# A change to a kernel

A Trainium2 kernel in raw Bass. Each change is traced through the code before it is run; then its result is given, and at the end why.

## The inputs

The reference program's inputs, by name, type and shape:

~~~text
x: float32 [2, 64, 96, 96]
L0_conv_n1_g: float32 [64]
L0_conv_n1_b: float32 [64]
L0_conv_w3: float32 [64, 1, 3, 3]
L0_conv_b3: float32 [64]
L0_conv_w5: float32 [64, 1, 5, 5]
L0_conv_b5: float32 [64]
L0_conv_w7: float32 [64, 1, 7, 7]
L0_conv_b7: float32 [64]
L0_conv_gate_w: float32 [64, 64]
L0_conv_gate_b: float32 [64]
L0_conv_proj_w: float32 [64, 64]
L0_conv_proj_b: float32 [64]
L0_conv_n2_g: float32 [64]
L0_conv_n2_b: float32 [64]
L0_conv_q_w: float32 [64, 64]
L0_conv_q_b: float32 [64]
L0_conv_k_w: float32 [64, 64]
L0_conv_k_b: float32 [64]
L0_conv_v_w: float32 [64, 64]
L0_conv_v_b: float32 [64]
~~~

## The kernel

This version passes the check below. Parts that the changes do not touch are left out, as marked.

~~~python
from contextlib import ExitStack
import numpy as np
import concourse.bass as bass
from concourse import mybir
F32 = mybir.dt.float32
F16 = mybir.dt.float16
ALU = mybir.AluOpType
ACT = mybir.ActivationFunctionType
AX = mybir.AxisListType
RMAX = bass.bass_isa.ReduceOp.max
B, C, H, W = 2, 64, 96, 96
P = 128
N = H * W
HR = H // 2
NHALF = HR * W
PAD = 3
XR = HR + 2 * PAD
HW_ = W + 2 * PAD
EPS = 1e-5
CH = 512
HCH = CH // 2
NCH = NHALF // CH
NBLK = N // CH
NPAIR = N // (2 * P)
NQT = CH // P
# ... lines 26 to 40 stand in the diff
PE_TAPS = TAPS - DVE_TAPS - POOL_TAPS
FIRST_ADD = 5
CROWS = 4
BAND = -(-HR * 5 // 9)
CCH = HR // CROWS
QK_TOP = 2.0 ** 14
ONE = 2.0 ** 14
M_ROW = 1.0 / (ONE * 64)
def program(nc, x, per_channel, gate_w, proj_w, q_w, k_w, v_w, out):
    with ExitStack() as ctx:
        def sb(name, shape, dt=F32):
            return ctx.enter_context(nc.sbuf_tensor(name, shape, dt))
        def sem(name):
            return ctx.enter_context(nc.semaphore(name))
        def flat(t):
            return t.rearrange("p a b -> p (a b)")
        x1_dram = nc.dram_tensor("x1_scratch", (B, C, N), F32, kind="Internal").ap()
        ident = sb("ident", [P, P])
        ident16 = sb("ident16", [P, P], F16)
        ones = sb("ones", [P, P])
        prm = sb("prm", [P, N_PRM])
        G1, B1, G2, B2, B3, B5, B7, GB, PB, VB, QB, KB = range(12)
        w3s = prm[:, 12:21]
        w5s = prm[:, 21:46]
        wc = prm[:, 46:95]
        bsum = sb("bsum", [P, 1])
# ... lines 67 to 71 left out
        hp = sb("hp", [P, XR, HW_])
# ... lines 73 to 86 left out
        QS = sb("QS", [P, 2, 3, CH], F16)
        QM = sb("QM", [P, 2, CH], F16)
        E = sb("E", [P, NSLOT, 2, CH])
        mxp = sb("mxp", [P, NQT, NCH])
        m4 = sb("m4", [P, NQT])
        negm = sb("negm", [P, NQT, P], F16)
        accA = sb("accA", [P, 2, CH])
# ... lines 94 to 102 stand in the diff
        V = x1[:].rearrange("p (h t c) -> p h t c", h=2, c=C)
        T = E[:, 0:2, :, :].rearrange("p a b c -> p (a b) c")
        gs = E[:, 2:4, :, :].rearrange("p a b c -> p (a b) c")
        prod = flat(QQ[:]).bitcast(F32).rearrange("p (h n) -> p h n", h=2)
        wnat = flat(E[:, 3, :, :])[:, 0:5 * P].rearrange("p (a b) -> p a b", a=5)
        diag = flat(KK[:])[:, 0:2 * PE_TAPS * P].bitcast(F32).rearrange("p (a b) -> p a b", b=P)
        QH, QL, KH, KL = QQ[:, 0, :], QQ[:, 1, :], KK[:, 0, :], KK[:, 1, :]
        ps = ctx.enter_context(nc.psum_tensor("ps", [P, 8, CH], F32))
        S_BANK, MX_BANK, ACC_BANK, SUM_BANK = 0, 4, 6, 7
# ... lines 112 to 127 left out
        m4_done = sem("m4_done")
        norm_done = sem("norm_done")
# ... lines 130 to 156 left out
        hi_ready = sem("hi_ready")
        lo_ready = sem("lo_ready")
        qs_in = [sem("qs_in0"), sem("qs_in1")]
# ... lines 160 to 167 stand in the diff
        mx_free = sem("mx_free")
        nm_ready = sem("nm_ready")
        mb_ready = sem("mb_ready")
        m_ready = sem("m_ready")
        s_ready = sem("s_ready")
        e_ready = sem("e_ready")
        pv_free = sem("pv_free")
        adda_free = sem("adda_free")
        addb_free = sem("addb_free")
# ... lines 177 to 184 stand in the diff
        o_ready = sem("o_ready")
        o_stored = [sem("o_stored0"), sem("o_stored1")]
        MAT_LOADS = [(w, i, h) for w, i in ((gate_w, WG), (proj_w, WP), (v_w, WV), (q_w, WQ), (k_w, WK))
                     for h in (0, 1)]
        QK_CHUNKS = [(0, 0)] + [(1, c) for c in range(NCH)] + [(0, c) for c in range(1, NCH)]
        def taps(t):
            dy, dx = divmod(t, 7)
            return dy, dx
        def window(t, r0, rows):
            dy, dx = taps(t)
            return hp[:, r0 + dy:r0 + dy + rows, dx:dx + W]
        def blk(b, j):
# ... lines 197 to 217 stand in the diff
        @block.sync
        def _(sp):
            def load_x(b):
                for band, (lo, hi) in enumerate(((0, PAD + BAND), (PAD + BAND, XR))):
                    for h in (0, 1):
                        a, z = max(lo, PAD * (1 - h)), min(hi, XR - PAD * h)
                        r = a - PAD + HR * h
                        sp.dma_start(xs[C * h:C * h + C, a:z, :], x[b, :, r:r + z - a, :]).then_inc(x_ready[band], 16)
            for par in (0, 1):
                sp.sem_inc(o_stored[par], 32)
            load_x(0)
            sp.dma_start(prm[:], per_channel[:, :]).then_inc(prm_in, 16)
            sp.wait_ge(const_ready, 2)
            for w, i, h in MAT_LOADS:
                sp.dma_start(wnat[C * h:C * h + C, i, C * h:C * h + C], w[:, :]).then_inc(mat_in, 16)
# ... lines 233 to 237 left out
            def stage_max_queries(at, half):
                for h in (0, 1):
                    sp.dma_start(QM[C * h:C * h + C, half, :], QH[C * half:C * half + C, bass.ds(at, CH)]
                                 ).then_inc(qm_in[half], 16)
# ... lines 242 to 249 left out
            def attend(b, i, par, store, queries=True, max_queries=True):
                n = blk(b, 2 * i + par)
                here, after, before = i * CH, (i + 1) * CH, (i - 1) * CH
                if not isinstance(i, int):
                    here, after, before = sp.snap(here), sp.snap(after), sp.snap(before)
                if queries:
                    if not (b == 0 and par == 0 and isinstance(i, int) and i == 0):
                        sp.wait_ge(s_ready, NPAIR * n)
                    stage_queries(after if par else here, 1 - par)
                if max_queries:
                    sp.wait_ge(mx_ready, NVIS * (n + 1))
                    stage_max_queries(after, par)
                if not (b == 0 and isinstance(i, int) and i == 0):
                    sp.wait_ge(o_ready, n)
                for h in (1, 0):
                    sp.dma_start(xst[C * h:C * h + C, par, :], x1_dram[b, :, pixels(here, par, h)]
                                 ).then_inc(xst_ready[par], 16)
                if store:
                    store_out(b, i - 1, before, par)
# ... lines 269 to 273 left out
            for b in range(B):
# ... lines 275 to 277 left out
                for h in (0, 1):
                    sp.dma_start(x1_dram[b, :, h * NHALF:(h + 1) * NHALF], x1[C * h:C * h + C, :]).then_inc(x1_stored, 16)
# ... lines 280 to 292 left out
            for par in (0, 1):
                sp.wait_ge(o_stored[par], 32 * (B * NBLK // 2 + 1))
        @block.gpsimd
        def _(pool):
            nc.gpsimd.memset(ident[:], 0.0).then_inc(pool_step, 1)
            nc.gpsimd.memset(ones[:], 1.0).then_inc(const_ready, 1)
            nc.gpsimd.memset(flat(wnat), 0.0).then_inc(const_ready, 1)
            pool.wait_ge(pool_step, 1)
            nc.gpsimd.affine_select(out=ident[:], in_=ident[:], compare_op=ALU.not_equal, fill=1.0, base=0,
                                    pattern=[[-1, P]], channel_multiplier=1).then_inc(const_ready, 1)
# ... lines 303 to 309 stand in the diff
                    if k > 1:
                        pool.wait_ge(prod_added, 2 * (k - 2) + h + 1)
                    at = x1[:, h * (NHALF // 2):(h + 1) * (NHALF // 2)]
# ... lines 313 to 351 stand in the diff
                    at = f[:, c * CH:(c + 1) * CH]
                    nc.gpsimd.tensor_tensor(at, at, gs[:, c % 3, :], ALU.mult).then_inc(fg_ready, 1)
                pool.wait_ge(hmax_ready, b + 1)
                nc.gpsimd.partition_all_reduce(bnd[:, 1:2], bnd[:, 0:1], P, RMAX).then_inc(hmax_all, 1)
                for c, (which, chunk) in enumerate(QK_CHUNKS):
                    n = 2 * NCH * b + c
                    cols = slice(chunk * CH, (chunk + 1) * CH)
                    hi, lo = ((QH, QL), (KH, KL))[which]
                    pool.wait_ge(t_ready, n + 1)
                    pool.wait_ge(hi_ready, n + 1)
# ... lines 362 to 425 stand in the diff
                                             scale=wc[:, TAPS - PE_TAPS + t:TAPS - PE_TAPS + t + 1])
                a.then_inc(diag_ready, 1)
# ... lines 428 to 433 left out
            def pad_half(b, h):
                act.wait_ge(aff_ready, 2 * b + 1)
                rows, ch = ((PAD, XR), (0, HR + PAD))[h], slice(C * h, C * h + C)
                nc.scalar.activation(hp[ch, rows[0]:rows[1], PAD:PAD + W], xs[ch, rows[0]:rows[1], :], ACT.Identity,
                                     bias=aff[ch, 1:2], scale=aff[ch, 0:1]).then_inc(hp_act, 1)
# ... lines 439 to 451 left out
            for b in range(B):
# ... lines 453 to 464 left out
                nc.scalar.activation(f[:, 0:H_ACT * CH], x1[:, 0:H_ACT * CH], ACT.Identity, bias=aff[:, 3:4],
                                     scale=aff[:, 2:3]).then_inc(h_act, 1)
                act.wait_ge(scale_ready, b + 1)
                for c, (which, chunk) in enumerate(QK_CHUNKS):
# ... lines 469 to 473 left out
                    nc.scalar.activation(T[:, c % 4, :], ps[:, c % 3, :], ACT.Identity,
                                         bias=plus, scale=by).then_inc(t_ready, 1)
                    nc.scalar.activation((QH, KH)[which][:, chunk * CH:(chunk + 1) * CH], ps[:, c % 3, :], ACT.Identity,
                                         bias=plus, scale=by).then_inc(hi_ready, 1)
# ... lines 478 to 480 left out
                for g in range(NCH):
                    act.wait_ge(v_ps, NCH * b + g + 1)
                    for h in (0, 1):
                        a = nc.scalar.activation(V[:, h, NQT * g:NQT * g + NQT, :], ps[:, ACC_BANK + g % 2, :].rearrange(
                            "p (t h c) -> p h t c", t=NQT, h=2)[:, h], ACT.Copy)
                    a.then_inc(v_out, 1)
                    if b + 1 < B and g in (2, 5):
# ... lines 488 to 508 stand in the diff
            def chain(ins):
# ... lines 510 to 516 stand in the diff
            dve.wait_ge(const_ready, 3)
            nc.vector.tensor_copy(ident16[:], ident[:]).then_inc(const_ready, 1)
            def joint_kernel():
                dve.wait_ge(prm_in, 16)
                for k, src in ((5, w5s), (3, w3s)):
# ... lines 522 to 525 left out
                nc.vector.tensor_tensor(bsum[:], bsum[:], prm[:, B7:B7 + 1], ALU.add).then_inc(wc_ready, 1)
            def weight_norms():
                dve.wait_ge(wt_ps, 1)
                nc.vector.tensor_copy(flat(wT[:, 0:4, :]), ps[:, 4, :])
                nc.vector.tensor_copy(wT[:, 4, :], ps[:, 5, 0:P]).then_inc(wt_ready, 1)
                for k in (0, 1):
                    nc.vector.tensor_reduce(wstat[:, k:k + 1], wnat[:, WQ + k, :], AX.X, ALU.add,
                                            apply_absolute_value=True)
                    last = nc.vector.tensor_reduce(wstat[:, 2 + k:3 + k], prm[:, QB + k:QB + k + 1], AX.X, ALU.max,
                                                   apply_absolute_value=True)
                last.then_inc(wstat_ready, 1)
            def norm(b, second, gamma, beta, col):
# ... lines 538 to 542 left out
                nc.vector.tensor_tensor(dev[:, 1:2], dev[:, 0:1], dev[:, 0:1], ALU.mult).then_inc(st_in, 1)
# ... lines 544 to 546 left out
                nc.vector.tensor_scalar(var[:, 0:1], tot[:, 1:2], EPS, None, ALU.add).then_inc(var_ready, 1)
                dve.wait_ge(root_ready, 2 * b + second + 1)
                chain(nc.vector.reciprocal(tot[:, 1:2], var[:, 1:2]))
                chain(nc.vector.tensor_tensor(var[:, 2:3], tot[:, 1:2], tot[:, 1:2], ALU.mult))
                chain(nc.vector.tensor_tensor(var[:, 2:3], var[:, 2:3], var[:, 0:1], ALU.mult))
                chain(nc.vector.tensor_scalar(var[:, 2:3], var[:, 2:3], -0.5, 1.5, ALU.mult, ALU.add))
                chain(nc.vector.tensor_tensor(tot[:, 1:2], tot[:, 1:2], var[:, 2:3], ALU.mult))
                chain(nc.vector.tensor_tensor(aff[:, col:col + 1], prm[:, gamma:gamma + 1], tot[:, 1:2], ALU.mult))
# ... lines 555 to 624 stand in the diff
                if (c + 1) * CH > BAND * W >= c * CH:
                    dve.wait_ge(x_ready[1], 32 * (b + 1))
                nc.vector.bn_stats(bn[:, c, :], x_in[:, c * CH:(c + 1) * CH]).then_inc(bn_done, 1)
            def pad():
# ... lines 629 to 631 left out
                nc.vector.tensor_scalar(hp[C:P, 0:HR + PAD, PAD:PAD + W], xs[C:P, 0:HR + PAD, :], aff[C:P, 0:1],
                                        aff[C:P, 1:2], ALU.mult, ALU.add).then_inc(hp_dve, 1)
                dve.wait_ge(hp_act, 1)
                dve.wait_ge(hp_dve, 1)
            def add_chunk(c):
                dve.wait_ge(cps_ready, c + 1)
                at = f[:, c * CROWS * W:(c + 1) * CROWS * W]
                nc.vector.tensor_tensor(at, at, ps[:, c % 4, 0:CROWS * W], ALU.add).then_inc(cps_out, 1)
# ... lines 640 to 645 left out
            for b in range(B):
# ... lines 647 to 687 left out
                nc.vector.scalar_tensor_tensor(out=bnd[:, 0:1], in0=bnd[:, 0:1], scalar=aff_abs[:, 0:1],
                                               in1=aff_abs[:, 1:2], op0=ALU.mult, op1=ALU.add).then_inc(hmax_ready, 1)
                nc.vector.tensor_scalar(f[:, H_ACT * CH:], x1[:, H_ACT * CH:], aff[:, 2:3], aff[:, 3:4], ALU.mult,
                                        ALU.add).then_inc(h_dve, 1)
# ... lines 692 to 699 left out
                nc.vector.tensor_scalar(bnd[:, 6:7], bnd[:, 6:7], C ** -0.5, None, ALU.mult).then_inc(scale_ready, 1)
                if b + 1 < B:
                    for c in range(NCH):
                        x_stats(b + 1, c)
                for c in range(NVIS):
# ... lines 705 to 722 stand in the diff
                pe.wait_ge(mat_in, 16 * len(MAT_LOADS))
                for i in range(5):
                    a = nc.tensor.transpose(ps[:, 4 + i // 4, (i % 4) * P:(i % 4 + 1) * P], wnat[:, i, :], ident[:])
                a.then_inc(wt_ps, 1)
            def stats(n):
                pe.wait_ge(st_in, n + 1)
                nc.tensor.matmul(ps[:, STAT_BANK, 0:2], ones[:], mv[:], start=True, stop=True).then_inc(st_ps, 1)
                pe.wait_ge(st_in, n + 2)
                nc.tensor.matmul(ps[:, STAT_BANK, 2:3], ones[:], dev[:, 1:2], start=True, stop=True).then_inc(st_ps, 1)
            def scores(par, p, peers):
                if peers is not None:
                    pe.wait_ge(e_ready, peers + 1)
                keys = slice(p * P, (p + 1) * P)
                for k, (of, part) in enumerate(((KH[:, keys], 0), (KL[:, keys], 0), (KH[:, keys], 1), (one16[:], 2))):
                    for t in (0, 1):
                        rows = slice(C * t, C * t + C)
                        a = nc.tensor.matmul(ps[:, S_BANK + 2 * (p % 2) + t, :], of[rows], QS[rows, par, part, :],
                                             start=(k == 0), stop=(k == 3))
                a.then_inc(s_ready, 1)
            def weigh(par, p, n):
                pe.wait_ge(e_ready, n + 2)
                for t in (0, 1):
                    a = nc.tensor.matmul(ps[C * t:C * t + C, ACC_BANK, :], V[:, t, p, :], E[:, slot_of(par, p), t, :],
                                         start=(p == 0), stop=(p == NPAIR - 1), skip_group_check=True)
                a.then_inc(pv_free, 1)
            def max_scores(half, qt, kc, m):
                pe.wait_ge(mx_free, m + 1)
                for t in (0, 1):
                    rows = slice(C * t, C * t + C)
# ... lines 752 to 805 stand in the diff
            pe.wait_ge(hp_dve, 1)
            for c in range(CCH):
# ... lines 808 to 816 left out
            for b in range(B):
                if b:
                    pe.wait_ge(e_ready, pair0(b, 0) + 1)
                def gate(c):
# ... lines 821 to 823 left out
                    if c >= 3:
                        pe.wait_ge(sig_ready, n - 2)
# ... lines 826 to 836 stand in the diff
                        gate(c + 2)
                    pe.wait_ge(fg_ready, n + 1)
                    if c >= 2:
                        pe.wait_ge(x1_ready, n - 1)
                    nc.tensor.matmul(ps[:, PROJ_BANK + c % 2, :], wT[:, WP, :], f[:, c * CH:(c + 1) * CH], start=True,
# ... lines 842 to 844 left out
                def block0_maxima(c):
                    kc, qt = divmod(c, NQT)
                    if c == 0:
                        pe.wait_ge(o_ready, NBLK * b + 1)
                        pe.wait_ge(qm_in[0], 32 * (NCH * b + 1))
                    if qt == 0:
                        pe.wait_ge(hi_ready, 2 * NCH * b + kc + 2)
                    max_scores(0, qt, kc, NVIS * blk(b, 0) + c)
                done = 0
# ... lines 854 to 868 left out
                for g in range(NCH):
                    if g >= 2:
                        pe.wait_ge(v_out, NCH * b + g - 1)
                    for q in range(max(each, NQT)):
                        if q < each and done < NVIS:
                            block0_maxima(done)
                            done += 1
                        if q < NQT:
                            t = NQT * g + q
                            a = nc.tensor.matmul(ps[:, ACC_BANK + g % 2, q * P:(q + 1) * P],
# ... lines 879 to 885 stand in the diff
                pe.wait_ge(v_out, NCH * (b + 1))
                pe.wait_ge(m_ready, blk(b, 0) + 1)
                pe.wait_ge(lo_ready, 2 * NCH * (b + 1))
# ... lines 889 to 899 stand in the diff
    nc = bacc.Bacc("TRN2", target_bir_lowering=False, num_devices=1)
    raw = {n.removeprefix("L0_conv_"): np.asarray(a) for n, a in inputs.items()}
    both = ("n1_g", "n1_b", "n2_g", "n2_b", "b3", "b5", "b7", "gate_b", "proj_b", "v_b", "q_b", "k_b")
    columns = [np.tile(raw[n], 2)[:, None] for n in both]
    columns += [np.tile(raw[n].reshape(C, -1), (2, 1)) for n in ("w3", "w5", "w7")]
# ... lines 905 to 907 left out
    for name, a in given.items():
        arrays[f"in_{name}"] = a = np.ascontiguousarray(a)
        args.append(nc.dram_tensor(f"in_{name}", a.shape, mybir.dt.from_np(a.dtype), kind="ExternalInput").ap())
# ... lines 911 to 914 left out
~~~

## The check

Each version is built for the chip and then run in the instruction-level simulator with its race detector on. The run must end, and the outputs must be finite and agree with the reference within bounds. A version can fail by a data race, a semaphore race, a deadlock, NaN or inf, wrong values, a read of memory that it has not written, or a refusal by the build. The simulator fills memory that was never written with NaN and refuses most reads of bytes that still belong to an earlier tile. The race detector takes semaphore waits and drains, with what follows from them, as order. Queue order serves between TensorE's matmuls and transposes, except in the row-tile case below; on another engine it does not order a compute instruction's write after an earlier compute instruction's read, whatever the distance. It also counts as data races, when nothing orders them, two engines on one PSUM bank and 32-partition quadrant, reads included; two matmuls from different row tiles of one tiling mode into one bank and quadrant; and two Pool instructions in which different Q7 cores both read or both write the same 16 partitions, the cores being counted from each operand's start partition. A wait on an engine's compute instruction covers its earlier compute instructions. Most reads of SBUF or PSUM bytes last written under another tensor's name are refused, padding included.

## Change 1, to the kernel above

~~~diff
--- before.py
+++ after.py
@@ -26,15 +26,24 @@
 NVIS = NQT * NCH
 GP = 4
 NG = NPAIR // GP
-STRIPS = 8
-SROWS = HR // STRIPS
 NSLOT = 8
 H_ACT = 4
 MX_FROM = 4
 MX_STATS = 2 * NCH - MX_FROM
 TAPS = 49
-TAP_AT = {5: (0, 2, 4, 5, 7), 7: (0, 1, 2, 3, 4, 5, 6)}
-NTAPPED = 7
+STRIPS = 8
+SROWS = HR // STRIPS
+NTAPPED = 5
+AHEAD = 4
+ROW_SUMS = 6
+RECS = 4
+LATE_TAPS, LATE_STRIPS = 7, STRIPS // 2
+POOL_UNITS = [(t, s) for t in range(1, TAPS - LATE_TAPS) for s in range(STRIPS)]
+EARLY_UNITS = len(POOL_UNITS)
+POOL_UNITS += [(t, s) for t in range(TAPS - LATE_TAPS, TAPS) for s in range(LATE_STRIPS, STRIPS)]
+DVE_UNITS = [(t, s) for t in range(TAPS - LATE_TAPS, TAPS) for s in range(LATE_STRIPS)]
+UNITS = [20] * (NBLK - 1)
+UNITS.append(len(POOL_UNITS) - sum(UNITS))
 N_PRM = 12 + 9 + 25 + TAPS
 DVE_TAPS = 22
 POOL_TAPS = 12
@@ -94,9 +103,10 @@
         accB = sb("accB", [P, CH])
         accS = sb("accS", [P, CH])
         tapped = sb("tapped", [P, NTAPPED, SROWS * W])
-        pvs = sb("pvs", [P, CH])
-        pvm = sb("pvm", [P, HCH])
+        pva = sb("pva", [P, HCH])
+        pvb = sb("pvb", [P, HCH])
         pvt = sb("pvt", [P, HCH])
+        rsum = sb("rsum", [P, HCH])
         rec = sb("rec", [P, HCH])
         xst = sb("xst", [P, 2, HCH])
         ot = sb("ot", [P, 2, HCH])
@@ -160,8 +170,8 @@
         qm_in = [sem("qm_in0"), sem("qm_in1")]
         f_filled = sem("f_filled")
         tap_made = sem("tap_made")
-        tap_taken = sem("tap_taken")
         tap_added = sem("tap_added")
+        late_added = sem("late_added")
         v_ps = sem("v_ps")
         v_out = sem("v_out")
         mx_ready = sem("mx_ready")
@@ -177,8 +187,8 @@
         accb_out = sem("accb_out")
         sum_ready = sem("sum_ready")
         rs_ready = sem("rs_ready")
-        rs_used = sem("rs_used")
-        pv_moved = sem("pv_moved")
+        rs_copied = sem("rs_copied")
+        rec_ready = sem("rec_ready")
         pv_summed = sem("pv_summed")
         acc_free = sem("acc_free")
         xst_ready = [sem("xst_ready0"), sem("xst_ready1")]
@@ -197,21 +207,11 @@
             return NBLK * b + j
         def slot_of(par, p):
             return (NPAIR * par + p) % NSLOT
-        HALF = STRIPS // 2
-        REST = [(dy, dx, s) for dx in (5, 6) for dy in range(7) for s in (0, HALF)]
-        REST = [REST[k:k + 7] for k in range(0, len(REST), 7)]
-        def convolving_blocks(engine, visit):
-            visit(0, 0, None, REST[0], 0)
-            done = HALF * 7
-            with engine.Fori(0, 7) as jj:
-                for par in (1, 0):
-                    taps = [(jj, dx, s) for dx in range(5) for s in ((HALF, 0)[par],)]
-                    visit(2 * jj + 2 - par, par, jj, taps, done + HALF * 5 * (2 * jj + 1 - par))
-            done += 7 * 2 * HALF * 5
-            for j, taps in zip(range(NBLK - 3, NBLK), REST[1:]):
-                visit(j, j % 2, None, taps, done)
-                done += HALF * 7
-            assert done == TAPS * STRIPS
+        def units_of(j, p):
+            first = sum(UNITS[:j])
+            return range(first + UNITS[j] * p // NPAIR, first + UNITS[j] * (p + 1) // NPAIR)
+        def strip_of(s):
+            return f[:, s * SROWS * W:(s + 1) * SROWS * W]
         def pair0(b, j):
             return NPAIR * blk(b, j)
         block = ctx.enter_context(nc.Block())
@@ -303,7 +303,6 @@
             nc.gpsimd.memset(flat(hp[:]), 0.0).then_inc(hp_zero, 1)
             nc.gpsimd.memset(one16[:], ONE).then_inc(const_ready, 1)
             nc.gpsimd.sem_inc(adda_free, NSLOT)
-            nc.gpsimd.sem_inc(tap_added, NTAPPED - 2)
             for k in range(1, POOL_TAPS):
                 for h in (0, 1):
                     pool.wait_ge(prod_ready, 2 * k + h + 1)
@@ -313,39 +312,46 @@
                     nc.gpsimd.tensor_tensor(at, at, prod[:, h, :], ALU.add).then_inc(prod_added, 1)
             pool.wait_ge(wstat_ready, 1)
             nc.gpsimd.partition_all_reduce(wmax[:], wstat[:], P, RMAX).then_inc(wmax_ready, 1)
-            def add_a(b, j, par, i):
-                n = pair0(b, j) + 2 * GP * i[0] + i[1]
-                pool.wait_ge(e_ready, n + 2)
-                pool.wait_ge(adda_free, NSLOT + n)
-                nc.gpsimd.tensor_tensor(accA[:, par, :], accA[:, par, :], E[:, slot_of(par, i[1]), 0, :], ALU.add
-                                        ).then_inc(adda_free, 1)
-            def first_a(b, j, par):
-                pool.wait_ge(e_ready, pair0(b, j) + 3)
-                nc.gpsimd.tensor_tensor(accA[:, par, :], E[:, slot_of(par, 0), 0, :], E[:, slot_of(par, 1), 0, :], ALU.add
-                                        ).then_inc(adda_free, 2)
-            def add_tap(strip, c, k):
-                pool.wait_ge(tap_made, k + 1)
-                pool.wait_ge(tap_added, NTAPPED - 2 + k)
-                pool.sem_inc(tap_taken, 1)
-                to = f[:, bass.ds(strip * (SROWS * W), SROWS * W)]
-                nc.gpsimd.tensor_tensor(to, to, tapped[:, c, :], ALU.add).then_inc(tap_added, 1)
-            def total(b, j, par):
-                pool.wait_ge(adda_free, NSLOT + pair0(b, j) + NPAIR)
-                pool.wait_ge(accb_out, blk(b, j) + 1)
-                pool.wait_ge(rs_ready, blk(b, j) + 1)
-                nc.gpsimd.tensor_tensor(accS[:], accA[:, par, :], accB[:], ALU.add).then_inc(sum_ready, 1)
-            def attend(b, j, par, first=False, taps=(), done=0):
-                first_a(b, j, par)
-                if not first:
-                    total(b, j - 1, 1 - par)
-                with pool.Fori(0, NG // 2) as gg:
-                    for p in range(2 * GP):
-                        add_a(b, j, par, (gg, p + 2))
-                        for c, (dy, dx, strip) in enumerate(taps):
-                            if TAP_AT[len(taps)][c] == p:
-                                add_tap(strip + gg, c, done + len(taps) * gg + c)
-                for p in range(2, GP):
-                    add_a(b, j, par, (NG // 2, p))
+            def add_a(n, p):
+                e = E[:, slot_of(n % 2, p), 0, :]
+                pool.wait_ge(e_ready, NPAIR * n + p + 2)
+                pool.wait_ge(adda_free, NSLOT + NPAIR * n + p)
+                nc.gpsimd.tensor_tensor(accA[:, n % 2, :], accA[:, n % 2, :], e, ALU.add).then_inc(adda_free, 1)
+            def first_a(n):
+                pool.wait_ge(e_ready, NPAIR * n + 3)
+                nc.gpsimd.tensor_tensor(accA[:, n % 2, :], E[:, slot_of(n % 2, 0), 0, :], E[:, slot_of(n % 2, 1), 0, :],
+                                        ALU.add).then_inc(adda_free, 2)
+            def add_tap(u):
+                pool.wait_ge(tap_made, u + 1)
+                if u >= STRIPS:
+                    pool.wait_ge(tap_added, u + 1 - LATE_STRIPS)
+                to = strip_of(POOL_UNITS[u][1])
+                nc.gpsimd.tensor_tensor(to, to, tapped[:, u % NTAPPED, :], ALU.add).then_inc(tap_added, 1)
+            def total(n):
+                pool.wait_ge(adda_free, NSLOT + NPAIR * (n + 1))
+                pool.wait_ge(accb_out, n + 1)
+                if n:
+                    pool.wait_ge(rs_ready, n)
+                nc.gpsimd.tensor_tensor(accS[:], accA[:, n % 2, :], accB[:], ALU.add).then_inc(sum_ready, 1)
+            def attend(b, j):
+                n = blk(b, j)
+                first_a(n)
+                if j:
+                    total(n - 1)
+                for p in range(2, NPAIR):
+                    add_a(n, p)
+                    if b + 1 < B:
+                        for u in units_of(j, p):
+                            add_tap(u)
+                    elif j and p == 12:
+                        pool.wait_ge(acc_free, 4 * n)
+                        if n > 1:
+                            pool.wait_ge(o_ready, n)
+                        nc.gpsimd.tensor_tensor(pvt[:], pva[:], pvb[:], ALU.add).then_inc(pv_summed, 1)
+                    elif j and p == 26:
+                        pool.wait_ge(rec_ready, RECS * n)
+                        pool.wait_ge(pv_summed, n)
+                        nc.gpsimd.tensor_tensor(pvt[:], pvt[:], rec[:], ALU.mult).then_inc(norm_done, 1)
             for b in range(B):
                 for c in range(NCH):
                     pool.wait_ge(sig_ready, NCH * b + c + 1)
@@ -362,64 +368,65 @@
                     nc.gpsimd.tensor_tensor(lo[:, cols], T[:, c % 4, :], hi[:, cols], ALU.subtract).then_inc(lo_ready, 1)
                 if b + 1 < B:
                     pool.wait_ge(f_filled, b + 1)
-                    convolving_blocks(pool, lambda j, par, jj, taps, done: attend(
-                        b, j, par, first=(jj is None and j == 0), taps=taps, done=done))
-                else:
-                    attend(b, 0, 0, first=True)
-                    with pool.Fori(0, (NBLK - 2) // 2) as jj:
-                        attend(b, 2 * jj + 1, 1)
-                        attend(b, 2 * jj + 2, 0)
-                    attend(b, NBLK - 1, 1)
-                total(b, NBLK - 1, 1)
+                for j in range(NBLK):
+                    attend(b, j)
+                total(blk(b, NBLK - 1))
         @block.scalar
         def _(act):
             act.sem_inc(e_ready, 1)
-            act.sem_inc(acc_free, 1)
-            def exponentials(b, j, par, i):
-                n = pair0(b, j) + 2 * GP * i[0] + i[1]
-                buf = i[1] % 2
-                act.wait_ge(s_ready, n + 1)
-                act.wait_ge(pv_free, n + 1)
-                act.wait_ge(adda_free, n + 1)
-                act.wait_ge(addb_free, n + 1)
-                nc.scalar.activation(flat(E[:, slot_of(par, i[1]), :, :]),
+            def exponentials(n, p):
+                m = NPAIR * n + p
+                buf = p % 2
+                act.wait_ge(s_ready, m + 1)
+                act.wait_ge(pv_free, m + 1)
+                act.wait_ge(adda_free, m + 1)
+                act.wait_ge(addb_free, m + 1)
+                nc.scalar.activation(flat(E[:, slot_of(n % 2, p), :, :]),
                                      flat(ps[:, S_BANK + 2 * buf:S_BANK + 2 * buf + 2, :]),
                                      ACT.Exp, scale=bnd[:, 6:7]).then_inc(e_ready, 1)
-            def move_pv(b, j):
-                act.wait_ge(pv_free, NSLOT + pair0(b, j) + NPAIR)
-                act.wait_ge(pv_summed, 2 * blk(b, j))
-                nc.scalar.activation(pvs[:], ps[:, ACC_BANK, :], ACT.Copy).then_inc(acc_free, 1)
-            def cross_pv(b, j):
-                act.wait_ge(acc_free, blk(b, j) + 2)
-                for h in (0, 1):
-                    nc.scalar.activation(pvm[C * h:C * h + C, :], pvs[C * (1 - h):C * (1 - h) + C, h * HCH:(h + 1) * HCH],
-                                         ACT.Copy).then_inc(pv_moved, 1)
-            def place_maxima(b, j, par):
-                act.wait_ge(mb_ready, blk(b, j) + 1)
-                nc.scalar.activation(QS[:, par, 2, :], ps[:, MX_BANK, :], ACT.Copy).then_inc(m_ready, 1)
-            def make_tap(dy, dx, strip, c, k):
-                act.wait_ge(tap_added, k + 1)
-                src = flat(hp[:])[:, bass.ds((strip * SROWS + dy) * HW_, SROWS * HW_)]
-                nc.scalar.activation(tapped[:, c, :].rearrange("p (y x) -> p y x", x=W),
-                                     src.rearrange("p (y x) -> p y x", x=HW_)[:, :, dx:dx + W], ACT.Copy,
-                                     scale=wc[:, bass.ds(7 * dy + dx, 1)]).then_inc(tap_made, 1)
-            def attend(b, j, par, first=False, last=False, taps=(), done=0):
-                exponentials(b, j, par, (0, 0))
-                exponentials(b, j, par, (0, 1))
-                if not first:
-                    move_pv(b, j - 1)
-                with act.Fori(0, NG // 2) as gg:
-                    for p in range(2 * GP):
-                        exponentials(b, j, par, (gg, p + 2))
-                        for c, (dy, dx, strip) in enumerate(taps):
-                            if TAP_AT[len(taps)][c] == p:
-                                make_tap(dy, dx, strip + gg, c, done + len(taps) * gg + c)
-                if not first:
-                    cross_pv(b, j - 1)
-                exponentials(b, j, par, (NG // 2, 2))
-                if not last:
-                    place_maxima(b, j + 1, 1 - par)
-                exponentials(b, j, par, (NG // 2, 3))
+            def move_pv(n):
+                act.wait_ge(pv_free, NSLOT + NPAIR * (n + 1))
+                if n:
+                    act.wait_ge(pv_summed, n)
+                for k, to in enumerate((pva, pvb)):
+                    for h in (0, 1):
+                        nc.scalar.activation(to[C * h:C * h + C, :], ps[C * k:C * k + C, ACC_BANK, h * HCH:(h + 1) * HCH],
+                                             ACT.Copy).then_inc(acc_free, 1)
+            def copy_row_sums(n, bank):
+                act.wait_ge(rs_ready, n + 1)
+                if n:
+                    act.wait_ge(rec_ready, RECS * n)
+                nc.scalar.activation(rsum[:], ps[:, bank, 0:HCH], ACT.Copy).then_inc(rs_copied, 1)
+            def widen_maxima(n):
+                act.wait_ge(m4_done, n + 1)
+                if n:
+                    act.wait_ge(mb_ready, n)
+                nc.scalar.activation(negm[:], m4[:].unsqueeze(2).to_broadcast([P, NQT, P]), ACT.Copy, scale=-M_ROW
+                                     ).then_inc(nm_ready, 1)
+            def place_maxima(n):
+                act.wait_ge(mb_ready, n + 1)
+                nc.scalar.activation(QS[:, n % 2, 2, :], ps[:, S_BANK, :], ACT.Copy).then_inc(m_ready, 1)
+            def make_tap(u):
+                t, s = POOL_UNITS[u]
+                if u >= NTAPPED:
+                    act.wait_ge(tap_added, u + 1 - NTAPPED)
+                nc.scalar.activation(tapped[:, u % NTAPPED, :].rearrange("p (y x) -> p y x", x=W),
+                                     window(t, s * SROWS, SROWS), ACT.Copy, scale=wc[:, t:t + 1]).then_inc(tap_made, 1)
+            def attend(b, j):
+                n = blk(b, j)
+                for p in range(NPAIR):
+                    exponentials(n, p)
+                    if p == 1 and j:
+                        move_pv(n - 1)
+                    if p == ROW_SUMS + 3 and j:
+                        copy_row_sums(n - 1, S_BANK)
+                    if p == NPAIR - 3 and j + 1 < NBLK:
+                        widen_maxima(n + 1)
+                    if p == NPAIR - 1 and j + 1 < NBLK:
+                        place_maxima(n + 1)
+                    if b + 1 < B and 2 <= p:
+                        for u in units_of(j, p):
+                            make_tap(u)
             def diagonals():
                 for t in range(PE_TAPS):
                     a = nc.scalar.activation(diag[:, t, :], ident[:], ACT.Copy,
@@ -488,21 +495,15 @@
                         pad_half(b + 1, g // 3)
                 if b + 1 < B:
                     act.wait_ge(v_ps, NCH * (b + 1))
-                    nc.scalar.activation(f[:], bsum[:].to_broadcast([P, NHALF]), ACT.Copy).then_inc(f_filled, 1)
-                place_maxima(b, 0, 0)
-                if b + 1 < B:
                     act.wait_ge(hp_act, 2 * b + 3)
-                    convolving_blocks(act, lambda j, par, jj, taps, done: attend(
-                        b, j, par, first=(jj is None and j == 0), last=(jj is None and j == NBLK - 1),
-                        taps=taps, done=done))
-                else:
-                    attend(b, 0, 0, first=True)
-                    with act.Fori(0, (NBLK - 2) // 2) as jj:
-                        attend(b, 2 * jj + 1, 1)
-                        attend(b, 2 * jj + 2, 0)
-                    attend(b, NBLK - 1, 1, last=True)
-                move_pv(b, NBLK - 1)
-                cross_pv(b, NBLK - 1)
+                    nc.scalar.activation(f[:].rearrange("p (y x) -> p y x", x=W), window(0, 0, HR), ACT.Identity,
+                                         bias=bsum[:], scale=wc[:, 0:1]).then_inc(f_filled, 1)
+                widen_maxima(blk(b, 0))
+                place_maxima(blk(b, 0))
+                for j in range(NBLK):
+                    attend(b, j)
+                move_pv(blk(b, NBLK - 1))
+                copy_row_sums(blk(b, NBLK - 1), MX_BANK + 1)
         @block.vector
         def _(dve):
             steps = [0]
@@ -510,7 +511,6 @@
                 steps[0] += 1
                 ins.then_inc(dve_step, 1)
                 dve.wait_ge(dve_step, steps[0])
-            dve.sem_inc(rs_used, 1)
             dve.sem_inc(o_ready, 1)
             dve.sem_inc(mx_free, 1)
             dve.sem_inc(addb_free, NSLOT)
@@ -555,70 +555,93 @@
                 chain(nc.vector.tensor_tensor(tot[:, 0:1], tot[:, 0:1], aff[:, col:col + 1], ALU.mult))
                 nc.vector.tensor_tensor(aff[:, col + 1:col + 2], prm[:, beta:beta + 1], tot[:, 0:1],
                                         ALU.subtract).then_inc(aff_ready, 1)
-            def reduce_max(m, at):
+            def reduce_max(m, v):
+                if v == 0 and m:
+                    dve.wait_ge(m4_done, m // NVIS)
                 dve.wait_ge(mx_ready, m + 1)
-                nc.vector.reduce_max(at, flat(ps[:, MX_BANK:MX_BANK + 2, :]), AX.X).then_inc(mx_free, 1)
-            def maxima(b, j):
-                f0 = blk(b, j)
-                dve.wait_ge(mx_free, 1 + NVIS * (f0 + 1))
+                nc.vector.reduce_max(flat(mxp[:])[:, v:v + 1], flat(ps[:, MX_BANK:MX_BANK + 2, :]), AX.X).then_inc(mx_free, 1)
+            def maxima(n):
+                dve.wait_ge(mx_free, 1 + NVIS * (n + 1))
+                if n:
+                    dve.wait_ge(nm_ready, n)
                 nc.vector.reduce_max(m4[:], mxp[:], AX.X).then_inc(m4_done, 1)
-                dve.wait_ge(m4_done, f0 + 1)
-                dve.wait_ge(mb_ready, f0)
-                nc.vector.tensor_scalar(negm[:], m4[:].unsqueeze(2).to_broadcast([P, NQT, P]), -M_ROW, None,
-                                        ALU.mult).then_inc(nm_ready, 1)
-            def add_b(b, j, par, i, new=False):
-                n = pair0(b, j) + 2 * GP * i[0] + i[1]
-                e = E[:, slot_of(par, i[1]), 1, :]
-                dve.wait_ge(e_ready, n + 2)
-                if new:
+            def add_b(n, p):
+                e = E[:, slot_of(n % 2, p), 1, :]
+                dve.wait_ge(e_ready, NPAIR * n + p + 2)
+                if p == 0:
                     nc.vector.tensor_copy(ps[:, SUM_BANK, :], e).then_inc(addb_free, 1)
                 else:
-                    dve.wait_ge(addb_free, NSLOT + n)
+                    dve.wait_ge(addb_free, NSLOT + NPAIR * n + p)
                     nc.vector.tensor_tensor(ps[:, SUM_BANK, :], ps[:, SUM_BANK, :], e, ALU.add).then_inc(addb_free, 1)
-            def sums_out(b, j):
-                dve.wait_ge(addb_free, NSLOT + pair0(b, j) + NPAIR)
-                dve.wait_ge(sum_ready, blk(b, j))
+            def sums_out(n):
+                dve.wait_ge(addb_free, NSLOT + NPAIR * (n + 1))
+                if n:
+                    dve.wait_ge(sum_ready, n)
                 nc.vector.tensor_copy(accB[:], ps[:, SUM_BANK, :]).then_inc(accb_out, 1)
-                dve.wait_ge(accb_out, blk(b, j) + 1)
-            def attend(b, j, par, first=False, last=False, jhalf=None):
-                m0 = NVIS * (blk(b, j) + 1)
-                if not first:
-                    sums_out(b, j - 1)
-                add_b(b, j, par, (0, 0), new=True)
-                with dve.Fori(0, NG // 2) as gg:
-                    for p in range(2 * GP):
-                        if not last:
-                            reduce_max(m0 + NCH * gg + p, mxp_at(gg, p))
-                        add_b(b, j, par, (gg, p + 1))
-                    if not last:
-                        reduce_max(m0 + NCH * gg + 2 * GP, mxp_at(gg, 2 * GP))
-                if not last:
-                    maxima(b, j + 1)
-                add_b(b, j, par, (NG // 2, 1))
-                add_b(b, j, par, (NG // 2, 2))
-                if not first:
-                    finish(b, j - 1, 1 - par, jhalf)
-                add_b(b, j, par, (NG // 2, 3))
-            def mxp_at(gg, c):
-                return flat(mxp[:])[:, bass.ds(NCH * gg + c, 1)]
-            def finish(b, j, par, jhalf):
-                f0 = blk(b, j)
-                done = (b * (NBLK // 2) + (j // 2 if jhalf is None else jhalf)) * 32
-                dve.wait_ge(pv_moved, 2 * f0 + 2)
-                for h in (0, 1):
-                    rows = slice(C * h, C * h + C)
-                    nc.vector.tensor_tensor(pvt[rows, :], pvs[rows, h * HCH:(h + 1) * HCH], pvm[rows, :],
-                                            ALU.add).then_inc(pv_summed, 1)
-                dve.wait_ge(rs_ready, f0 + 2)
-                nc.vector.reciprocal(rec[:], ps[:, MX_BANK + 1, 0:HCH]).then_inc(rs_used, 1)
-                dve.wait_ge(pv_summed, 2 * f0 + 2)
-                dve.wait_ge(rs_used, f0 + 2)
+                dve.wait_ge(accb_out, n + 1)
+            def reciprocals(n, k):
+                dve.wait_ge(rs_copied, n + 1)
+                if n:
+                    dve.wait_ge(norm_done, n)
+                at = slice(k * HCH // RECS, (k + 1) * HCH // RECS)
+                nc.vector.reciprocal(rec[:, at], rsum[:, at]).then_inc(rec_ready, 1)
+            def sum_pv(n):
+                dve.wait_ge(acc_free, 4 * (n + 1))
+                dve.wait_ge(o_ready, n + 1)
+                nc.vector.tensor_tensor(pvt[:], pva[:], pvb[:], ALU.add).then_inc(pv_summed, 1)
+            def normalize(n):
+                dve.wait_ge(rec_ready, RECS * (n + 1))
+                dve.wait_ge(pv_summed, n + 1)
                 nc.vector.tensor_tensor(pvt[:], pvt[:], rec[:], ALU.mult).then_inc(norm_done, 1)
-                dve.wait_ge(norm_done, f0 + 1)
-                dve.wait_ge(xst_ready[par], done + 32)
-                dve.wait_ge(o_stored[par], done + 32)
-                nc.vector.scalar_tensor_tensor(out=ot[:, par, :], in0=pvt[:], scalar=prm[:, VB:VB + 1],
-                                               in1=xst[:, par, :], op0=ALU.add, op1=ALU.add).then_inc(o_ready, 1)
+            def write_out(b, j):
+                n = blk(b, j)
+                done = (b * (NBLK // 2) + j // 2) * 32
+                dve.wait_ge(norm_done, n + 1)
+                dve.wait_ge(xst_ready[j % 2], done + 32)
+                dve.wait_ge(o_stored[j % 2], done + 32)
+                nc.vector.scalar_tensor_tensor(out=ot[:, j % 2, :], in0=pvt[:], scalar=prm[:, VB:VB + 1],
+                                               in1=xst[:, j % 2, :], op0=ALU.add, op1=ALU.add).then_inc(o_ready, 1)
+            def late_tap(k):
+                t, s = DVE_UNITS[k]
+                dve.wait_ge(tap_added, EARLY_UNITS)
+                if k:
+                    dve.wait_ge(late_added, k)
+                at = strip_of(s).rearrange("p (y x) -> p y x", x=W)
+                nc.vector.scalar_tensor_tensor(out=at, in0=window(t, s * SROWS, SROWS), scalar=wc[:, t:t + 1], in1=at,
+                                               op0=ALU.mult, op1=ALU.add).then_inc(late_added, 1)
+            def attend(b, j):
+                n = blk(b, j)
+                add_b(n, 0)
+                for p in range(NPAIR):
+                    if p < NPAIR - AHEAD:
+                        if j + 1 < NBLK:
+                            if j:
+                                reduce_max(NVIS * (n + 1) + AHEAD + p, AHEAD + p)
+                            else:
+                                v = p + p // 8
+                                reduce_max(NVIS * (n + 1) + v, v)
+                    elif j + 2 < NBLK:
+                        v = p - (NPAIR - AHEAD)
+                        reduce_max(NVIS * (n + 2) + v, v)
+                    if p + 1 < NPAIR:
+                        add_b(n, p + 1)
+                    if j == 0 and p < NPAIR - AHEAD and p % 8 == 7:
+                        reduce_max(NVIS * (n + 1) + p + p // 8 + 1, p + p // 8 + 1)
+                    if p == NPAIR - AHEAD - 1 and j + 1 < NBLK:
+                        maxima(n + 1)
+                    if j:
+                        if p in (11, 14, 17, 20):
+                            reciprocals(n - 1, (p - 11) // 3)
+                        if p == 13 and b + 1 < B:
+                            sum_pv(n - 1)
+                        if p == 23 and b + 1 < B:
+                            normalize(n - 1)
+                        if p == 30:
+                            write_out(b, j - 1)
+                    if b + 1 < B and j == NBLK - 1:
+                        for k in range(len(DVE_UNITS) * p // NPAIR, len(DVE_UNITS) * (p + 1) // NPAIR):
+                            late_tap(k)
+                sums_out(n)
             def x_stats(b, c):
                 if c == 0:
                     dve.wait_ge(x_ready[0], 32 * (b + 1))
@@ -705,18 +728,18 @@
                     kc, qt = divmod(c, NQT)
                     if b + 1 < B and c == MX_STATS:
                         norm(b + 1, 0, G1, B1, 0)
-                    reduce_max(NVIS * blk(b, 0) + c, mxp[:, qt, kc:kc + 1])
-                maxima(b, 0)
-                attend(b, 0, 0, first=True)
-                with dve.Fori(0, (NBLK - 2) // 2) as jj:
-                    attend(b, 2 * jj + 1, 1, jhalf=jj)
-                    attend(b, 2 * jj + 2, 0, jhalf=jj)
-                attend(b, NBLK - 1, 1, last=True)
-                sums_out(b, NBLK - 1)
-                finish(b, NBLK - 1, 1, None)
+                    reduce_max(NVIS * blk(b, 0) + c, NCH * qt + kc)
+                maxima(blk(b, 0))
+                for j in range(NBLK):
+                    attend(b, j)
+                n = blk(b, NBLK - 1)
+                for k in range(RECS):
+                    reciprocals(n, k)
+                sum_pv(n)
+                normalize(n)
+                write_out(b, NBLK - 1)
         @block.tensor
         def _(pe):
-            pe.sem_inc(rs_ready, 1)
             pe.sem_inc(pv_free, NSLOT)
             pe.wait_ge(const_ready, 5)
             def transpose_weights():
@@ -752,54 +775,64 @@
                     a = nc.tensor.matmul(ps[:, MX_BANK + t, :], QM[rows, half, qt * P:(qt + 1) * P],
                                          KH[rows, kc * CH:(kc + 1) * CH], start=True, stop=True)
                 a.then_inc(mx_ready, 1)
-            def spread_maxima(b, j):
-                pe.wait_ge(nm_ready, blk(b, j) + 1)
+            def spread_maxima(n):
+                pe.wait_ge(nm_ready, n + 1)
                 for q in range(NQT):
-                    a = nc.tensor.matmul(ps[:, MX_BANK, q * P:(q + 1) * P], negm[:, q, :], ident16[:], start=True, stop=True)
+                    for h in (0, 1):
+                        a = nc.tensor.matmul(ps[C * h:C * h + C, S_BANK, q * P:(q + 1) * P], negm[:, q, 0:C], ident16[:],
+                                             start=True, stop=True)
                 a.then_inc(mb_ready, 1)
-            def row_sums(b, j):
-                pe.wait_ge(sum_ready, blk(b, j) + 1)
+            def row_sums(n, bank):
+                pe.wait_ge(sum_ready, n + 1)
                 for h in (0, 1):
-                    a = nc.tensor.matmul(ps[C * h:C * h + C, MX_BANK + 1, 0:HCH], ones[:, 0:C],
+                    a = nc.tensor.matmul(ps[C * h:C * h + C, bank, 0:HCH], ones[:, 0:C],
                                          accS[:, h * HCH:(h + 1) * HCH], start=True, stop=True)
                 a.then_inc(rs_ready, 1)
-            def attend(b, i, par, first=False, last=False):
+            def attend(b, i, par, first=False, looks=2):
                 j = 2 * i + par
+                n = blk(b, j)
                 n0 = pair0(b, j)
-                m0 = NVIS * (blk(b, j) + 1)
                 staged = (b * NCH + i + par + 1) * 64
                 max_staged = (b * NCH + i + par + 1) * 32
-                if not first:
-                    pe.wait_ge(rs_used, blk(b, j))
-                if not last:
-                    pe.wait_ge(qm_in[1 - par], max_staged)
+                ahead_staged = (b * NCH + i + 2) * 32
+                def visit(p):
+                    if p < NPAIR - AHEAD:
+                        if looks:
+                            v = p + (p // 8 if first else AHEAD)
+                            max_scores(1 - par, v // NCH, v % NCH, NVIS * (n + 1) + v)
+                    elif looks == 2:
+                        v = p - (NPAIR - AHEAD)
+                        max_scores(par, v // NCH, v % NCH, NVIS * (n + 2) + v)
                 for p in range(0, NPAIR, 2):
-                    qt, kc = divmod(p, 2 * GP)
-                    n, m = n0 + p, m0 + NCH * qt + kc
-                    looks = qt < NQT and not last
-                    if looks:
-                        max_scores(1 - par, qt, kc, m)
+                    if p == 0 and looks:
+                        pe.wait_ge(qm_in[1 - par], max_staged)
+                    if p == NPAIR - AHEAD and looks == 2:
+                        pe.wait_ge(qm_in[par], ahead_staged)
+                    visit(p)
                     if p + 2 < NPAIR:
-                        scores(par, p + 2, n + 1)
-                        scores(par, p + 3, n + 2)
-                    elif not last:
-                        pe.wait_ge(m_ready, blk(b, j) + 2)
+                        if p == ROW_SUMS + 2 and not first:
+                            pe.wait_ge(rs_copied, n)
+                        scores(par, p + 2, n0 + p + 1)
+                        scores(par, p + 3, n0 + p + 2)
+                    elif looks:
+                        pe.wait_ge(m_ready, n + 2)
                         pe.wait_ge(qs_in[1 - par], staged)
-                        scores(1 - par, 0, n + 1)
-                        scores(1 - par, 1, n + 2)
-                    if looks:
-                        max_scores(1 - par, qt, kc + 1, m + 1)
-                    if p == NPAIR - 4:
-                        if not last:
-                            spread_maxima(b, j + 1)
-                        if not first:
-                            row_sums(b, j - 1)
-                    if p == 0:
-                        pe.wait_ge(acc_free, blk(b, j) + 1)
-                    weigh(par, p, n)
-                    if looks and kc + 2 == 2 * GP:
-                        max_scores(1 - par, qt, NCH - 1, m + 2)
-                    weigh(par, p + 1, n + 1)
+                        scores(1 - par, 0, n0 + p + 1)
+                        scores(1 - par, 1, n0 + p + 2)
+                    visit(p + 1)
+                    if p == 0 and not first:
+                        pe.wait_ge(acc_free, 4 * n)
+                    weigh(par, p, n0 + p)
+                    if p == ROW_SUMS and not first:
+                        pe.wait_ge(e_ready, n0 + p + 4)
+                        row_sums(n - 1, S_BANK)
+                    if p == NPAIR - 4 and looks:
+                        pe.wait_ge(e_ready, n0 + p + 4)
+                        spread_maxima(n + 1)
+                    if first and looks and p < NPAIR - AHEAD and p % 8 == 6:
+                        v = p + 1 + p // 8 + 1
+                        max_scores(1 - par, v // NCH, v % NCH, NVIS * (n + 1) + v)
+                    weigh(par, p + 1, n0 + p + 1)
             stats(0)
             pe.wait_ge(diag_ready, 1)
             pe.wait_ge(hp_act, 1)
@@ -826,11 +859,12 @@
                     nc.tensor.matmul(ps[:, c % 3, :], wT[:, WG, :], f[:, c * CH:(c + 1) * CH], start=True,
                                      stop=True).then_inc(gate_ready, 1)
                 if b:
-                    pe.wait_ge(tap_added, NTAPPED - 2 + TAPS * STRIPS)
+                    pe.wait_ge(tap_added, len(POOL_UNITS))
+                    pe.wait_ge(late_added, len(DVE_UNITS))
                 gate(0)
                 gate(1)
                 if b:
-                    row_sums(b - 1, NBLK - 1)
+                    row_sums(blk(b, 0) - 1, MX_BANK + 1)
                 for c in range(NCH):
                     n = NCH * b + c
                     if c + 2 < NCH:
@@ -879,7 +913,7 @@
                                                  f[:, t * P:(t + 1) * P], wT[:, WV, :], start=True, stop=True)
                             if q == NQT - 1:
                                 a.then_inc(v_ps, 1)
-                spread_maxima(b, 0)
+                spread_maxima(blk(b, 0))
                 pe.wait_ge(qs_in[0], 64 * (NCH * b + 1))
                 if b + 1 < B:
                     pe.wait_ge(aff_ready, 2 * b + 3)
@@ -889,11 +923,13 @@
                 scores(0, 0, None)
                 scores(0, 1, None)
                 attend(b, 0, 0, first=True)
-                with pe.Fori(0, NCH - 1) as ii:
+                with pe.Fori(0, NCH - 2) as ii:
                     attend(b, ii, 1)
                     attend(b, ii + 1, 0)
-                attend(b, NCH - 1, 1, last=True)
-            row_sums(B - 1, NBLK - 1)
+                attend(b, NCH - 2, 1)
+                attend(b, NCH - 1, 0, looks=1)
+                attend(b, NCH - 1, 1, looks=0)
+            row_sums(B * NBLK - 1, MX_BANK + 1)
 def kernel(**inputs):
     import concourse.bacc as bacc
     from concourse.bass_utils import run_bass_kernel_spmd
~~~

### Trace

1. The diff, hunk by hunk.
- Constants: `NTAPPED = 5`, `AHEAD = 4`, `ROW_SUMS = 6`, `RECS = 4`, the lists `POOL_UNITS`, `DVE_UNITS`, `UNITS`.
- SBUF: `pvs`, `pvm` become `pva`, `pvb`, `rsum`; `tapped` shrinks to 5 slots.
- Semaphores: `tap_taken`, `rs_used`, `pv_moved` go; `late_added`, `rs_copied`, `rec_ready` come.
- `convolving_blocks` gives way to `units_of(j, p)` and `strip_of`.
- Pool: loops unrolled, `add_tap(u)`, pv sum and normalize for the last batch.
- Scalar: `move_pv`, `copy_row_sums`, `widen_maxima`, `place_maxima`, `make_tap(u)`, a new fill of `f`.
- Vector: look-ahead maxima, `late_tap`, split `reciprocals`, `sum_pv`, `normalize`, `write_out`.
- Tensor: `spread_maxima` and `row_sums` use `S_BANK`; `visit` looks ahead; three peeled last blocks.

2. Numbers. N = 9216, NHALF = 4608, NCH = 9, NQT = 4, NVIS = 36, NPAIR = 36, NBLK = 18, SROWS = 6. Space per partition: 3072 bytes leave (`pvs` 2048, `pvm` 1024), 3072 arrive, and `tapped` drops by 2 * 2304. No growth.

3. `row_sums(n - 1, S_BANK)` at p = 6. Is bank 0 free? Scores 8 were written there, in the same trip. `pe.wait_ge(e_ready, n0 + p + 4)` is n0 + 10; with the initial 1 that is the end of exponential 8. The next scores into bank 0 are scores 10, issued at p = 8 after `pe.wait_ge(rs_copied, n)`, and the copy comes on Scalar at p = 9. Exponential 9 reads banks 2 and 3. Closed on both sides by those waits.

4. `spread_maxima(n + 1)` at p = 32. It waits e_ready n0 + 36, exponential 34 finished, and that was bank 0's last reader. Scalar's `widen_maxima` stands at p = 33, `place_maxima` after exponential 35, and scores for the next block wait `m_ready` n + 2. Exponential 34 needs pv_free n0 + 35, hence weigh 26 only, which was issued earlier. No cycle here.

5. `move_pv` reads the accumulator bank after `pv_free` reaches 8 + 36(n + 1), so every weigh of block n has finished. PE's weigh 0 of the next block waits `acc_free` 4(n + 1). The reads start at partitions 0 and 64, with outputs at 0 and 64. `pva` and `pvb` are rewritten after `pv_summed` n. Ordered.

6. Maxima order. In block 0 the first 36 visits are v = p + p // 8 plus the extras at p = 7, 15, 23, 31: v = 8, 17, 26, 35. PE's extra at p = 6 (v = 8) comes after `visit(7)`, and Vector's after p = 7: same order. From block 1 on, v = 4..35 follow the four looked at ahead. `mxp` column 0 is overwritten only after `m4_done` m // 36, that is n + 2 for the next-but-one block, which `maxima(n + 1)` posts at p = 31.

7. Unit lists. POOL_UNITS: 41 taps * 8 strips = 328, plus 7 * 4 = 28, together 356. UNITS is 17 times 20 and a last 16. DVE_UNITS is 28. The totals fit. Which (block, p) visits each unit?
`range(first + UNITS[j] * p // NPAIR, first + UNITS[j] * (p + 1) // NPAIR)`:
- p = 0: 0 // 36 = 0 to 20 // 36 = 0, empty.
- p = 1: 20 // 36 = 0 to 40 // 36 = 1, so unit first + 0.
- p = 2: 1 to 60 // 36 = 1, empty.
- p = 3: 1 to 80 // 36 = 2, unit first + 1.
- p = 35: 700 // 36 = 19 to 20, unit first + 19.

8. Is p = 1 ever used? Pool iterates `for p in range(2, NPAIR)` and only there calls `add_tap`. Scalar has `if b + 1 < B and 2 <= p:`. Both omit p = 1. Thus unit 0 is dropped in block 0, unit 20 in block 1, unit 40 in block 2, and so on for 17 blocks. The last block with 16 gives 32 // 36 = 0 at p = 1, so it loses none. No other call of `make_tap` or `add_tap` is in the printed code of either engine's attend.

9. Do the semaphores tolerate it? They carry absolute unit numbers: `pool.wait_ge(tap_made, u + 1)`, `act.wait_ge(tap_added, u + 1 - NTAPPED)`, `pool.wait_ge(tap_added, u + 1 - LATE_STRIPS)`. The old `sem_inc` on `tap_added` is gone, and nothing printed compensates.
Block 0, one unit missing: Pool's unit 1 waits tap_made 2, so units 1 and 2 must be made; neither has a wait on Scalar. Unit 2 waits for 3, met by unit 3. Unit 6 on Scalar waits tap_added 2 while Pool can add up to unit 4 (units 1..5 give five). It runs.

10. Block boundary: Pool's unit 19 wants tap_made 20; block 0 made 19. Scalar supplies unit 21 at p = 3 of block 1, which waits tap_added 17; Pool has added units 1..18, 18 in all. Exponential 39 needs adda_free 40 and Pool has 44. Passes.

11. Block 1, two missing. Pool's unit u, before it runs, has u - 2 added. It needs u + 1 made, so Scalar must have made unit u + 2, which waits tap_added u - 2. Just met, for u up to 37: tap_made 38 is units 1..19 and 21..39; unit 39 waits tap_added 35, and Pool before 37 has 19 + 16 = 35.

12. Unit 38. Pool waits tap_made 39. The units through block 1 give 38. The next that Scalar makes is unit 41 (40 is dropped), in block 2 at p = 3, with `act.wait_ge(tap_added, 37)`. Pool has added units 1..19 and 21..37: 19 + 17 = 36. Pool waits for Scalar's 39th increment, Scalar for Pool's 37th. No other engine increments either semaphore. The cycle holds on every schedule.

13. Could a race be met before it? A missing unit makes the count waits stricter, not looser: slot u % 5 is rewritten only once at least u - 4 adds are done, which covers unit u - 5. A strip is read again with u - 3 adds done, which covers unit u - 8 of that strip. Steps 3 to 6 found the other new accesses of blocks 0 and 1 ordered. Writes of `rec` wait `norm_done`; `rsum` is rewritten after `rec_ready`; `negm` after `mb_ready`. The fill of `f` moves into one activation with `bsum` as bias and `wc[:, 0:1]` as scale, per-partition operands of a legal form, and Pool waits `f_filled`.

14. Weighing. The dropped taps would give wrong values if the run ended. It does not: in batch 0, Pool halts at unit 38 late in block 1 and Scalar at unit 41 early in block 2, while the other engines run dry behind them. The forecast is a deadlock, certain on every schedule.

Verdict before the run: it deadlocks (chance of passing: 3 in 100).

### Result

The version deadlocked.

~~~text
DeadlockException: Deadlock detected!
simulate(): machine quiescent with 22 timeline(s) still parked — deadlock:
  Core 0: ACT waits for PL, PL waits for ACT.
  The program has branches, so an instruction said to be still to come may never run.
  Core 0: ACT is stuck at I-6346 (Activation, kernel.py:413): tap_added (Sem151) is 36 and must be >= 37. PL I-899 (TensorTensor, kernel.py:329) would 
~~~

## Trying a fix

Steps 8 and 12 found it: the message's ACT, with `tap_added` at 36 and needing 37, is `make_tap(41)`. The Pool half of the message is cut. `units_of` must spread each block's units over exactly the positions 2 to 35 that both engines visit; mending it there keeps both in step.

~~~diff
--- before.py
+++ after.py
@@ -210,5 +210,5 @@
         def units_of(j, p):
             first = sum(UNITS[:j])
-            return range(first + UNITS[j] * p // NPAIR, first + UNITS[j] * (p + 1) // NPAIR)
+            return range(first + UNITS[j] * (p - 2) // (NPAIR - 2), first + UNITS[j] * (p - 1) // (NPAIR - 2))
         def strip_of(s):
             return f[:, s * SROWS * W:(s + 1) * SROWS * W]
~~~

At p = 2 the range starts at `first`, and at p = 35 it ends at `first + UNITS[j]`, so all 356 units run once and in order. `tap_made` and `tap_added` then match the absolute numbers, and both engines place a unit at the same p. Block 17 starts at unit 340, past `EARLY_UNITS`, so `late_tap` can begin. No space changes. The risk is a second fault in the later blocks or batch 1, which the deadlock hid. Chance of passing: 80 in 100.

The patched version passed the check.

The pass confirms that the patch cures the deadlock and that the batch 1 code behind it holds; the patched version was not run on a chip. It adds no wait and gives up no part of the change. The other mend would be in both callers, letting Pool and Scalar also take units at `p = 1`: of the two positions that they skip, the old formula gives `p = 0` an empty range in every block. That mend was not run.

## Why change 1 failed

The rule that decides comes from the code. Where waits name absolute unit numbers, every number needs its increment, and here each semaphore is raised only by the engine waiting on the other.

Before the change, both engines took their taps from `convolving_blocks`, and `assert done == TAPS * STRIPS` checked its count. `units_of` has no such check against the `p` at which it is called.

A chip would hang too, since the Trainium skill's page "Debugging Trainium Hangs" lists unsatisfiable semaphore waits as a cause. That was not run.

The trace in hindsight. The forecast was right. Steps 7, 8 and 12 decided it and hold, and the message confirms the `tap_added` pair and the cycle of Scalar and Pool. The dropped taps as wrong values, raised in step 14, are the same fault and are gone in the patched version. Its pass also agrees with step 13, which expected no race in front of the deadlock.

To carry over. When work units are dealt out by a floor-division formula over a loop index, check that every index at which the formula yields a unit is one at which each of the engines calls it; indices with an empty range may be skipped. Where waits use absolute unit numbers, count the increments across the block boundaries.
